# First mask group of the attention loop built early, in a reserved ring slot, with a per-half ACT/DVE mask split

A Trainium2 kernel in raw Bass, reviewed for correctness before it was run.

## The reference

~~~python
import numpy as np
import jax
import jax.numpy as jnp
def _softmax(x, axis=-1):
    return jax.nn.softmax(x, axis=axis)
def _gelu(x):
    return jax.nn.gelu(x, approximate=True)
def _silu(x):
    return jax.nn.silu(x)
def _sigmoid(x):
    return jax.nn.sigmoid(x)
def _layernorm(x, axis=-1, eps=1e-05):
    m = jnp.mean(x, axis=axis, keepdims=True)
    v = jnp.var(x, axis=axis, keepdims=True)
    return (x - m) / jnp.sqrt(v + eps)
def _scatter_add(tgt, idx, src, axis=0):
    return tgt.at[idx].add(src)
def _segment_sum(src, seg, n):
    return jax.ops.segment_sum(src, seg, n)
kernel_name = 'mk_adj_preln_d2_adj_r2_13adc2'
def setup_inputs(seed: int=0):
    np.random.seed(seed)
    _w = jnp.asarray
    def _rec_inputs():
        import jax
        import jax.numpy as jnp
        _gk = jax.random.key(seed)
        x = -0.0002928 + 1 * jax.random.normal(jax.random.fold_in(_gk, 1), (2048, 512), jnp.float32)
        _w = (1.0 + jnp.arange(2048, dtype=jnp.float32)) ** (-0.5)
        _w = _w / _w.mean()
        _pij = jnp.clip(0.00390625 * _w[:, None] * _w[None, :], 0.0, 1.0)
        _a = jax.random.uniform(jax.random.fold_in(_gk, 2), (2048, 2048)) < _pij
        _af = _a.astype(jnp.float32)
        adj = _af
        return (x, adj)
    x, adj = _rec_inputs()
    def _L0_gnn_setup():
        import jax, jax.numpy as jnp
        import numpy as np
        N = 2048
        D_IN = 512
        H = 16
        DH = D_IN // H
        ALPHA = 0.2
        MASK_VAL = -65500.0
        key = jax.random.key(seed)
        ks = jax.random.split(key, 7)
        x = jax.random.normal(ks[0], (N, D_IN), dtype=jnp.float32)
        adj = jax.random.randint(ks[1], (N, N), 0, 2).astype(jnp.float32)
        s = 1.0 / np.sqrt(D_IN)
        W_seq = jax.random.normal(ks[2], (D_IN, D_IN), dtype=jnp.float32) * s
        a1 = jax.random.normal(ks[3], (DH,), dtype=jnp.float32) / np.sqrt(DH)
        a2 = jax.random.normal(ks[4], (DH,), dtype=jnp.float32) / np.sqrt(DH)
        W_out = jax.random.normal(ks[5], (D_IN, D_IN), dtype=jnp.float32) * s
        b_out = jax.random.normal(ks[6], (D_IN,), dtype=jnp.float32) * 0.01
        return {'x': x, 'adj': adj, 'W_seq': W_seq, 'a1': a1, 'a2': a2, 'W_out': W_out, 'b_out': b_out}
    _L0_gnn_all = _L0_gnn_setup()
    _L0_gnn_in = {k: v for k, v in _L0_gnn_all.items() if k in ('W_seq', 'a1', 'a2', 'W_out', 'b_out')}
    del _L0_gnn_all
    def _L1_gnn_setup():
        import jax, jax.numpy as jnp
        import numpy as np
        NBITS = 4
        N_NODES = 4096
        IN_F = 512
        OUT_F = 512
        def _act_quant(x, alpha, b):
            n = float(2 ** b - 1)
            xd = x / alpha
            xc = jnp.minimum(xd, 1.0)
            xq = jnp.round(xc * n) / n
            return xq * alpha
        def _weight_quant(w, alpha, b):
            n = float(2 ** b - 1)
            wd = w / alpha
            wc = jnp.clip(wd, -1.0, 1.0)
            wq = jnp.round(jnp.abs(wc) * n) / n * jnp.sign(wc)
            return wq * alpha
        key = jax.random.key(seed)
        k1, k2, k3 = jax.random.split(key, 3)
        stdv = 1.0 / np.sqrt(OUT_F)
        inp = {'input': jax.random.uniform(k1, (N_NODES, IN_F), dtype=jnp.float32), 'adj': jax.random.uniform(k2, (N_NODES, N_NODES), dtype=jnp.float32), 'adj_scaling_factor': jnp.float32(2.0), 'weight': jax.random.uniform(k3, (IN_F, OUT_F), minval=-stdv, maxval=stdv, dtype=jnp.float32), 'wgt_alpha': jnp.float32(3.0), 'act_alpha': jnp.float32(1.0), 'act_alpha2': jnp.float32(1.0)}
        return inp
    _L1_gnn_all = _L1_gnn_setup()
    _L1_gnn_in = {k: v for k, v in _L1_gnn_all.items() if k in ('adj_scaling_factor', 'weight', 'wgt_alpha', 'act_alpha', 'act_alpha2')}
    del _L1_gnn_all
    return {'x': x, 'adj': adj, 'L0_gnn_W_seq': _L0_gnn_in['W_seq'], 'L0_gnn_a1': _L0_gnn_in['a1'], 'L0_gnn_a2': _L0_gnn_in['a2'], 'L0_gnn_W_out': _L0_gnn_in['W_out'], 'L0_gnn_b_out': _L0_gnn_in['b_out'], 'L1_gnn_adj_scaling_factor': _L1_gnn_in['adj_scaling_factor'], 'L1_gnn_weight': _L1_gnn_in['weight'], 'L1_gnn_wgt_alpha': _L1_gnn_in['wgt_alpha'], 'L1_gnn_act_alpha': _L1_gnn_in['act_alpha'], 'L1_gnn_act_alpha2': _L1_gnn_in['act_alpha2']}
def reference(x, adj, L0_gnn_W_seq, L0_gnn_a1, L0_gnn_a2, L0_gnn_W_out, L0_gnn_b_out, L1_gnn_adj_scaling_factor, L1_gnn_weight, L1_gnn_wgt_alpha, L1_gnn_act_alpha, L1_gnn_act_alpha2):
    import jax
    import jax.numpy as jnp
    def _L0_gnn_ref(x, adj, W_seq, a1, a2, W_out, b_out):
        import jax, jax.numpy as jnp
        import numpy as np
        N = 2048
        D_IN = 512
        H = 16
        DH = D_IN // H
        ALPHA = 0.2
        MASK_VAL = -65500.0
        seq = (x @ W_seq).reshape(N, H, DH)
        score1 = jnp.einsum('nhd,d->hn', seq, a1)
        score2 = jnp.einsum('nhd,d->hn', seq, a2)
        scores = score1[:, :, None] + score2[:, None, :]
        scores = jax.nn.leaky_relu(scores, negative_slope=ALPHA)
        scores = scores + (1.0 - adj)[None, :, :] * MASK_VAL
        attn = jax.nn.softmax(scores, axis=-1)
        hidden = jnp.einsum('hij,jhd->ihd', attn, seq).reshape(N, D_IN)
        hidden = hidden @ W_out + b_out
        return jax.nn.elu(hidden)
    def _L1_gnn_ref(input, adj, adj_scaling_factor, weight, wgt_alpha, act_alpha, act_alpha2):
        import jax, jax.numpy as jnp
        import numpy as np
        NBITS = 4
        N_NODES = 4096
        IN_F = 512
        OUT_F = 512
        def _act_quant(x, alpha, b):
            n = float(2 ** b - 1)
            xd = x / alpha
            xc = jnp.minimum(xd, 1.0)
            xq = jnp.round(xc * n) / n
            return xq * alpha
        def _weight_quant(w, alpha, b):
            n = float(2 ** b - 1)
            wd = w / alpha
            wc = jnp.clip(wd, -1.0, 1.0)
            wq = jnp.round(jnp.abs(wc) * n) / n * jnp.sign(wc)
            return wq * alpha
        bit = NBITS
        wb = bit - 1
        mean = jax.lax.stop_gradient(jnp.mean(weight))
        std = jax.lax.stop_gradient(jnp.std(weight, ddof=1))
        w_norm = (weight - mean) / std
        weight_q = _weight_quant(w_norm, wgt_alpha, wb)
        x = _act_quant(input, act_alpha, bit)
        wgt_delta = wgt_alpha / (2 ** (bit - 1) - 1)
        act_delta = act_alpha / (2 ** bit - 1)
        support = jnp.matmul(x / act_delta, weight_q / wgt_delta)
        support = support * act_delta * wgt_delta
        support = jax.nn.relu(support)
        support_q = _act_quant(support, act_alpha2, bit)
        support_delta = act_alpha2 / (2 ** bit - 1)
        output = jnp.matmul(adj / adj_scaling_factor, support_q / support_delta)
        return output * adj_scaling_factor * support_delta
    h = jnp.maximum(_layernorm(x, axis=-1), 0.0)
    x = x + _L0_gnn_ref(h, adj, L0_gnn_W_seq, L0_gnn_a1, L0_gnn_a2, L0_gnn_W_out, L0_gnn_b_out)
    h = jnp.maximum(_layernorm(x, axis=-1), 0.0)
    x = x + _L1_gnn_ref(h, adj, L1_gnn_adj_scaling_factor, L1_gnn_weight, L1_gnn_wgt_alpha, L1_gnn_act_alpha, L1_gnn_act_alpha2)
    return x
_drawn_inputs = setup_inputs
def setup_inputs(seed=0):
    import zlib
    import numpy as np
    out = dict(_drawn_inputs(seed))
    spreads = {}
    factors = {'L0_gnn_b_out': 3.284}
    for name, (base, spread) in spreads.items():
        noise = np.random.default_rng([zlib.crc32(name.encode()), seed]).standard_normal(out[name].shape)
        drawn = base * np.exp(spread * noise) if base else spread * noise
        out[name] = jnp.asarray(drawn.astype(out[name].dtype))
    for name, factor in factors.items():
        out[name] = (out[name] * factor).astype(out[name].dtype)
    return out
~~~

## The kernel before

This version passed the check below.

Parts that the change does not touch are left out, as marked.

~~~python
from contextlib import ExitStack
from types import SimpleNamespace
import concourse.bass as bass
from concourse import mybir
F32 = mybir.dt.float32
F16 = mybir.dt.float16
FP8 = mybir.dt.float8e4
U8 = mybir.dt.uint8
U32 = mybir.dt.uint32
ALU = mybir.AluOpType
ACT = mybir.ActivationFunctionType
AX_X = mybir.AxisListType.X
AX_XY = mybir.AxisListType.XY
RMAX = bass.bass_isa.ReduceOp.max
RADD = bass.bass_isa.ReduceOp.add
P = 128
SLOPE = 0.2
EPS = 1e-5
ACT_LEVELS = 15.0
WGT_LEVELS = 7.0
MAGIC = 1.5 * 2.0 ** 23
SHARP = 2.0 ** 100
# ... lines 23 to 25 left out
H_SCALE = 2.0 ** 8
W_TOP = 2.0 ** 4
V_TOP = 2.0 ** 15
DEN_TOP = 2.0 ** 8
def gat_block_kernel(nc, x, adj, w_seq, a1, a2, w_out, b_out, adj_sf, w_l1, wgt_alpha, act_alpha, act_alpha2, out):
    N, D = x.shape
    DH = a1.shape[0]
    H = D // DH
    NT = N // P
    KC = D // P
    HP = 2
    NPAIR = H // HP
    NHALF = 2
    HN = N // NHALF
    HT = HN // P
    C = DH + 1
    HC = 2 * 2 * C
    WA = D + 2 * H
    JG = 4
    UG = NT // JG
    NG = HP * UG
    RING = NHALF * UG
    BODY = 2 * NHALF
    NU = NPAIR * NHALF
    HB = 4
    XG = 2
    XT = slice(XG * JG, XG * JG + JG)
    ACT_OF = [2, 3, 3, 4, 0, 0, 4, 3]
    ACT_UNIT = sum(ACT_OF)
    assert len(ACT_OF) == NG and sum(ACT_OF[HP * XG:HP * XG + HP]) == 0 and HT == 8 and N % (4 * P) == 0
    with ExitStack() as ctx:
        def sb(name, shape, dt):
            return ctx.enter_context(nc.sbuf_tensor(name, shape, dt))
        adjT = sb("adjT", [P, NT, N], U8)
        seqh = sb("seqh", [P, NT, H, DH], F32)
        region = sb("region", [P, 16384], F32)
        vparts = sb("vparts", [P, 2, NT, HP * HC], F16)
        s1row = sb("s1row", [P, NHALF, HP, HN], F32)
        wout16 = sb("wout16", [P, KC, 2, D], F16)
        wq = sb("wq", [P, KC, D], F16)
        vtmp = sb("vtmp", [P, 2, NT, HP, C], F32)
        sums = sb("sums", [P, 2, HT, HP, 2, C], F32)
        comb = sb("comb", [P, HT, HP, C], F32)
        rden = sb("rden", [P, HT, HP], F32)
        identf = sb("identf", [P, P], F32)
        identh = sb("identh", [P, P], F16)
        brow = sb("brow", [P, D], F32)
        s12 = sb("s12", [P, NT, 2 * H], F32)
        expab = sb("expab", [P, 2, NT, H], F32)
        denab = sb("denab", [P, 2, NT, H], F32)
        uvals = sb("uvals", [P, NT, H, 2], F32)
        tmpn = sb("tmpn", [P, NT, H], F32)
        tmps = sb("tmps", [P, NT, H], F32)
        negs2 = sb("negs2", [P, 2, HP, NT], F32)
        sharp2 = sb("sharp2", [P, 2, HP, NT], F32)
        s1T = sb("s1T", [P, NT // 4, P], F32)
        maxes = sb("maxes", [P, H], F32)
        gmaxes = sb("gmaxes", [P, H], F32)
        deg = sb("deg", [P, NT], F32)
        empty = sb("empty", [P, NT], F32)
        fscale = sb("fscale", [P, NT], F32)
        par = sb("par", [P, 40], F32)
        lnst = sb("lnst", [P, 2, 6], F32)
        lnmv = sb("lnmv", [P, 2, 2], F32)
        lnve = sb("lnve", [P, 2], F32)
        lnrs = sb("lnrs", [P, 2], F32)
        lnrq = sb("lnrq", [P, 2], F32)
        lnnm = sb("lnnm", [P, 2], F32)
        def carver(start):
            at = [start]
            def carve(n):
                at[0] += n
                assert at[0] <= 16384
                return region[:, at[0] - n:at[0]]
            return carve
        masks8 = region[:].bitcast(U8).rearrange("p (s h t n) -> p s h t n", s=RING, h=HP, t=JG)
        masks = region[:].bitcast(FP8).rearrange("p (s h t n) -> p s h t n", s=RING, h=HP, t=JG)
        masksw = region[:].bitcast(U32).rearrange("p (s h t n) -> p s h t n", s=RING, h=HP, t=JG)
        adjTw = adjT[:].rearrange("p t n -> p (t n)").bitcast(U32).rearrange("p (t n) -> p t n", t=NT)
        adjT8 = adjT[:].rearrange("p t n -> p (t n)").bitcast(FP8).rearrange("p (t n) -> p t n", t=NT)
        diffw = wout16[:].rearrange("p c l n -> p (c l n)").bitcast(U32).rearrange("p (h t n) -> p h t n", h=HP, t=JG)
        diff = wout16[:].rearrange("p c l n -> p (c l n)").bitcast(FP8).rearrange("p (h t n) -> p h t n", h=HP, t=JG)
        carve = carver(0)
        adjf = carve(2 * N).rearrange("p (b n) -> p b n", b=2)
        adjb = carve(N).bitcast(F16).rearrange("p (b n) -> p b n", b=2)
        xs = carve(2 * D).rearrange("p (b n) -> p b n", b=2)
        hf = carve(2 * D).rearrange("p (b n) -> p b n", b=2)
        h16 = carve(2 * D).bitcast(F16).rearrange("p (b l n) -> p b l n", b=2, l=2)
        wseq = carve(KC * WA).rearrange("p (c n) -> p c n", c=KC)
        wseq16 = carve(KC * WA).bitcast(F16).rearrange("p (c l n) -> p c l n", c=KC, l=2)
        hT = vtmp[:].rearrange("p a t h c -> p (a t h c)")[:, 0:HB * D].bitcast(F16).rearrange(
            "p (b l c n) -> p b l c n", b=HB, l=2, c=KC)
        vflat = vparts[:].rearrange("p a b c -> p (a b c)")
        prods = [v.rearrange("p (c h d) -> p c h d", c=KC, h=H) for v in (
            vflat[:, 0:2 * KC * D].bitcast(F32), sums[:].rearrange("p a t h k c -> p (a t h k c)")[:, 0:KC * D])]
        s1flat = s1row[:].rearrange("p a b c -> p (a b c)")
        wout = s1flat[:, 0:KC * D].rearrange("p (c n) -> p c n", c=KC)
        w1raw = s1flat[:, HP * HN:HP * HN + KC * D]
# ... lines 124 to 138 left out
        bank = [ctx.enter_context(nc.psum_tensor(f"bank{i}", [P, 512], F32)) for i in range(8)]
# ... lines 140 to 143 left out
        PAR = """adj_sf wgt_alpha act_alpha act_alpha2 minus_half minus_one minus_magic one w1_sum w1_total w1_nmean
            w1_ss w1_sstot w1_var w1_rstd w1_scale r_wa r_aa r_aa2 quant_scale deltas sup_scale r_sf sf_sf out_scale
            ws_part ws_max ws_c ws_r ws_back wo_part wo_max wo_c wo_r wo_scale v_bound v_r half_magic warm z_back""".split()
        names = """wseq_in arow_in par_in w1_in wout_in brow_in const_zero const_ready
            ws_part_ready ws_max_ready ws_chain wseq_scaled wseq_high wseq_split prod0 prod1 wa_summed wa_high wa_ready
            bn_done stats_ready ve_done rstd_done rq_done nm_ready h_ready hlow_ready hTp_ready hT_ready
            seqp_ready seq_done scorep_ready score_done adj_cast empty_done adj_fixed adjp_lo adjp_hi adjT_lo adjT_hi
            w1_sum_ready w1_total_ready w1_nmean_ready w1_ss_ready w1_sstot_ready w1_scale_ready w1_chain wq_ready
            params_ready param_chain s1Tp_ready s1T_copied s1_stored
            wo_part_ready wo_max_ready wo_high wo_ready zback_ready
            maxes_ready gmax_ready negs2_ready prep_chain prep_dve prep_exp vals_ready u_ready
            s2_staged value_chain staged region_left mask_free act_masks masks_made masks_ready diff_ready
            bank_full evac_done comb_mul comb_add rden_done r_free gate
            x1_loaded hid_high hid_low hidp_ready hidT_ready zsum_ready z_ready e_ready r_ready x1_ready cbn_done
            cstats_ready cve crs crq cnm h2_ready qb_ready qTp_ready qT_ready supp_ready us_ready us_up sup_ready
            fin_full fin_done""".split()
        s = SimpleNamespace(**{n: ctx.enter_context(nc.semaphore(n)) for n in names})
        x_in = [ctx.enter_context(nc.semaphore(f"x_in{b}")) for b in range(2)]
        adj_in = [ctx.enter_context(nc.semaphore(f"adj_in{b}")) for b in range(2)]
        s1row_in = [ctx.enter_context(nc.semaphore(f"s1row_in{f}")) for f in range(NHALF)]
        out_done = [ctx.enter_context(nc.semaphore(f"out_done{b}")) for b in range(4)]
        s1_dram = nc.dram_tensor("s1_rows", (H, N), F32, kind="Internal").ap()
        def settled(eng):
            eng.sem_inc(s.gate)
        block = ctx.enter_context(nc.Block())
        A_STEPS = NT + 3
        SCORE_STEPS = [u + (4 if u < NT // 2 else 3 if u < NT - 2 else 2) for u in range(NT)]
# ... lines 171 to 173 left out
        C_STEPS = NT + 8
        EARLY = {NT + 1: [(0, 8)], NT + 2: [(1, 9)], NT + 3: [(0, 10), (2, 8)], NT + 4: [(1, 11), (3, 8)],
                 NT + 5: [(2, 12), (0, 12)], NT + 6: [(3, 13), (1, 13)], NT + 7: [(0, 14), (2, 14)]}
        @block.sync
        def _(sp):
# ... lines 179 to 193 left out
            def store_s1(c):
                sp.wait_ge(s.s1T_copied, c + 1)
                for g in range(4):
                    t = 4 * c + g
                    sp.dma_start(s1_dram[:, t * P:(t + 1) * P], s1T[2 * H * g:2 * H * g + H, c, :]).then_inc(s.s1_stored, 16)
            def row_load(f, pair):
                src = s1_dram[bass.ds(pair * HP, HP), f * HN:(f + 1) * HN]
                sp.dma_start(s1row[:, f, :, :], src.partition_broadcast(P)).then_inc(s1row_in[f], 16)
            for f in range(NHALF):
                for c in (2 * f, 2 * f + 1):
# ... lines 204 to 206 left out
            with sp.Fori(1, NPAIR) as pair:
                for f in range(NHALF):
                    sp.wait_ge(s.masks_ready, pair * (2 * NG) + (f - 1) * NG)
                    row_load(f, pair)
            sp.dma_start(brow[:], b_out.rearrange("(a n) -> a n", a=1).broadcast_to((P, D))).then_inc(s.brow_in, 16)
            sp.wait_ge(s.masks_ready, (NU - 1) * NG)
            sp.dma_start(wout, w_out.rearrange("(c p) n -> p c n", p=P)).then_inc(s.wout_in, 16)
            sp.wait_ge(s.mask_free, RING + (NU - 1) * UG)
            for c in range(4):
                sp.dma_start(x1[:, 4 * c:4 * c + 4, :],
                             x.rearrange("(t p) n -> p t n", p=P)[:, 4 * c:4 * c + 4, :]).then_inc(s.x1_loaded, 16)
            sp.wait_ge(s.masks_ready, NU * NG)
            sp.dma_start(w1raw.rearrange("p (c n) -> p c n", c=KC),
                         w_l1.rearrange("(c p) n -> p c n", p=P)).then_inc(s.w1_in, 16)
# ... lines 221 to 226 left out
        def _(pool):
# ... lines 228 to 235 left out
            pool.wait_ge(s.const_ready, 7)
            def norm_scalars(t, scale, stats, ve, rs, rq, nm):
                b = t % 2
                pool.wait_ge(stats, t + 1)
                pool.tensor_scalar(lnve[:, b:b + 1], lnmv[:, b, 1:2], EPS, scale ** -2, ALU.add, ALU.mult).then_inc(ve, 1)
                pool.wait_ge(ve, t + 1)
                pool.tensor_tensor(lnrs[:, b:b + 1], lnve[:, b:b + 1], pc("minus_half"), ALU.pow).then_inc(rs, 1)
# ... lines 243 to 293 left out
            pool.sem_inc(s.r_free)
            pool.wait_ge(s.maxes_ready, 1)
            pool.partition_all_reduce(gmaxes[:], maxes[:], P, RMAX).then_inc(s.gmax_ready, 1)
            VC = 3
            def stage_s2(pair, buf):
                heads = bass.ds(pair * HP, HP)
                pool.tensor_copy(negs2[:, buf].rearrange("p h t -> p t h"), tmpn[:, :, heads]).then_inc(s.s2_staged, 1)
                pool.tensor_copy(sharp2[:, buf].rearrange("p h t -> p t h"), tmps[:, :, heads]).then_inc(s.s2_staged, 1)
            def difference(unit, f):
                pool.wait_ge(s.masks_ready, unit * NG + HP * (XG + 1))
                if not isinstance(unit, int) or unit > 0:
                    pool.wait_ge(s.mask_free, unit * UG + (RING - UG + XG + 1))
                    settled(pool)
                for h in range(HP):
# ... lines 308 to 310 left out
                ins.then_inc(s.diff_ready, 1)
            def stage_values(pair, buf, groups):
                heads = bass.ds(pair * HP, HP)
                if groups[0] == 0 and (not isinstance(pair, int) or pair > 0):
                    pool.wait_ge(s.staged, pair * UG)
                    settled(pool)
                parts = vparts[:, buf].rearrange("p t (h a l c) -> p a l t h c", h=HP, a=2, l=2)
# ... lines 318 to 320 left out
                for g in groups:
                    tiles = slice(g * JG, (g + 1) * JG)
                    for a in range(2):
                        factor = expab[:, a, tiles, heads].unsqueeze(3).to_broadcast([P, JG, HP, DH])
                        pool.tensor_tensor(vtmp[:, a, tiles, :, 0:DH], seqh[:, tiles, heads, :], factor, ALU.mult)
                        pool.tensor_tensor(parts[:, a, 0, tiles, :, 0:DH], seqh[:, tiles, heads, :], factor,
                                           ALU.mult).then_inc(s.value_chain, 1)
                    pool.wait_ge(s.value_chain, pair * (VC * UG) + (g * VC + 2))
                    settled(pool)
                    pool.tensor_tensor(parts[:, 0, 1, tiles], vtmp[:, 0, tiles], parts[:, 0, 0, tiles],
                                       ALU.subtract).then_inc(s.value_chain, 1)
                    pool.tensor_tensor(parts[:, 1, 1, tiles], vtmp[:, 1, tiles], parts[:, 1, 0, tiles],
                                       ALU.subtract).then_inc(s.staged, 1)
            def combine(unit, pair, f, stages=(0, 1, 2)):
                heads = bass.ds(pair * HP, HP)
                if 0 in stages:
                    pool.wait_ge(s.evac_done, unit * HT + 2 * HT)
                    settled(pool)
                    pool.tensor_tensor(sums[:, f], sums[:, f],
# ... lines 340 to 346 left out
                if 2 in stages:
                    pool.wait_ge(s.rden_done, unit + 1)
                    settled(pool)
                    pool.tensor_tensor(seqh[:, f * HT:(f + 1) * HT, heads, :], comb[:, :, :, 0:DH],
                                       rden[:].unsqueeze(3).to_broadcast([P, HT, HP, DH]), ALU.mult).then_inc(s.r_free, 1)
            pool.wait_ge(s.negs2_ready, 2)
            stage_s2(0, 0)
            stage_s2(1, 1)
            pool.wait_ge(s.seq_done, NT)
            pool.wait_ge(s.vals_ready, 2)
            stage_values(0, 0, range(UG))
            difference(0, 0)
# ... lines 359 to 385 left out
            pool.wait_ge(s.w1_total_ready, 1)
            pool.tensor_scalar(pc("w1_nmean"), pc("w1_total"), -1.0 / (D * D), None, ALU.mult).then_inc(s.w1_nmean_ready, 1)
            hidden_low(0)
            hidden_low(1)
# ... lines 390 to 405 left out
        def _(act):
            for t in range(A_STEPS):
                b = t % 2
                if t < NT:
# ... lines 410 to 414 left out
                    act.activation(hf[:, b], xs[:, b, :], ACT.Relu, bias=lnnm[:, b:b + 1],
                                   scale=lnrs[:, b:b + 1]).then_inc(s.h_ready, 1)
                    if t == 1:
                        act.wait_ge(s.wseq_scaled, 1)
                        act.activation(wseq16[:, :, 0, 0:D], wseq[:, :, 0:D], ACT.Copy).then_inc(s.wseq_high, 1)
                    act.wait_ge(adj_in[b], 16 * (t // 2 + 1))
                    if t >= 2:
                        act.wait_ge(s.adjp_hi, t - 1)
                    act.activation(adjb[:, b, :], adjf[:, b, :], ACT.Copy, accum_out=deg[:, t:t + 1]).then_inc(s.adj_cast, 1)
                u = t - 1
                if 0 <= u < NT:
                    act.wait_ge(s.adjp_lo, u + 1)
                    act.activation(adjT[:, 0:8, u * P:(u + 1) * P], bank16[5], ACT.Copy, scale=float(MONE8)).then_inc(s.adjT_lo, 1)
                if t in S1T_STEPS:
                    c = S1T_STEPS.index(t)
                    act.wait_ge(s.s1Tp_ready, c + 1)
                    act.activation(s1T[:, c, :], bank[7][:, 256:256 + P], ACT.Copy).then_inc(s.s1T_copied, 1)
            act.wait_ge(s.prep_dve, 1)
            act.activation(expab[:], expab[:], ACT.Exp).then_inc(s.prep_exp, 1)
            act.wait_ge(s.prep_dve, 2)
            act.activation(uvals[:], uvals[:], ACT.Exp).then_inc(s.prep_exp, 1)
            act.activation(pc("warm"), pc("one"), ACT.Sigmoid)
            with act.Fori(0, NPAIR // 2) as body:
                for j in range(BODY):
                    w, f = j // NHALF, j % NHALF
                    unit = body * BODY + j
                    act.wait_ge(s1row_in[f], body * 32 + (16 * w + 16))
                    act.wait_ge(s.s2_staged, body * 4 + (2 * w + 2))
                    for g in range(UG):
                        if g == XG:
                            continue
                        act.wait_ge(s.mask_free, unit * UG + (g + 1))
                        settled(act)
                        for h in range(HP):
                            for jt in range(ACT_OF[g * HP + h]):
                                act.activation(masks[:, f * UG + g, h, jt, :], s1row[:, f, h, :], ACT.Sigmoid,
                                               bias=sharp2[:, w, h, g * JG + jt:g * JG + jt + 1], scale=SHARP,
                                               saturate=False).then_inc(s.act_masks, 1)
            def hidden_high(t):
                act.wait_ge(s.r_free, NU if t < HT else NU + 1)
                if t >= 2:
                    act.wait_ge(s.hidp_ready, t - 1)
                    act.wait_ge(s.hid_low, t - 1)
                act.activation(hid16[:, t % 2, 0], seqh[:, t].rearrange("p h d -> p (h d)"), ACT.Copy).then_inc(s.hid_high, 1)
            act.wait_ge(s.zback_ready, 1)
            act.wait_ge(s.mask_free, RING + (NU - 1) * UG + XG + 1)
            act.activation(wout16[:, :, 0, :], wout, ACT.Copy, scale=pc("wo_scale")).then_inc(s.wo_high, 1)
            act.wait_ge(s.w1_in, 16)
            act.activation(wqflat, w1raw, ACT.Copy, accum_out=pc("w1_sum")).then_inc(s.w1_sum_ready, 1)
            act.wait_ge(s.staged, NPAIR * UG)
            act.wait_ge(s.mask_free, RING + (NU - 2) * UG)
            hidden_high(0)
            hidden_high(1)
            act.wait_ge(s.w1_nmean_ready, 1)
            act.wait_ge(s.w1_sum_ready, 1)
            act.activation(wqflat, w1raw, ACT.Square, bias=pc("w1_nmean"), accum_out=pc("w1_ss")).then_inc(s.w1_ss_ready, 1)
            act.wait_ge(s.params_ready, 1)
            for t in range(C_STEPS):
                u = t - 3
                if 0 <= u < NT:
                    act.wait_ge(s.z_ready, u + 1)
                    if u >= 2:
                        act.wait_ge(s.x1_ready, u - 1)
                    act.activation(es[:, u % 2, :], zs[:, u % 2, :], ACT.Exp, bias=pc("one")).then_inc(s.e_ready, 1)
                u = t
                if u < NT:
# ... lines 481 to 488 left out
                if 0 <= u < NT:
                    act.wait_ge(s.supp_ready, u + 1)
                    if u >= 2:
                        act.wait_ge(s.sup_ready, u - 1)
                    act.activation(us[:, u % 2, :], bank[6 + u % 2][:], ACT.Relu, scale=pc("sup_scale")).then_inc(s.us_ready, 1)
                u = t - 8
                if 0 <= u < NT:
                    act.wait_ge(s.us_up, u + 1)
                    if u // JG == XG:
                        act.activation(supq[:, u, :], us[:, u % 2, :], ACT.Identity, bias=pc("half_magic"),
                                       scale=-0.5).then_inc(s.sup_ready, 1)
                    else:
                        act.activation(supq[:, u, :], us[:, u % 2, :], ACT.Identity, bias=pc("minus_magic")).then_inc(s.sup_ready, 1)
                u = t - 3
                if 0 <= u < NT:
# ... lines 504 to 506 left out
                    act.activation(h2[:, u % 2, :], x1[:, u, :], ACT.Relu, bias=lnnm[:, u % 2:u % 2 + 1],
                                   scale=lnrq[:, u % 2:u % 2 + 1]).then_inc(s.h2_ready, 1)
        @block.vector
        def _(dve):
# ... lines 511 to 553 left out
                dve.tensor_scalar(wqflat, w1raw, MAGIC, -MAGIC, ALU.add, ALU.add).then_inc(s.wq_ready, 1)
            def statistics(t):
                b = t % 2
                dve.wait_ge(x_in[b], 16 * (t // 2 + 1))
                dve.bn_stats(lnst[:, b, :], xs[:, b, :]).then_inc(s.bn_done, 1)
                dve.wait_ge(s.bn_done, t + 1)
                if t >= 2:
                    dve.wait_ge(s.nm_ready, t - 1)
                dve.bn_aggr(lnmv[:, b, :], lnst[:, b, :]).then_inc(s.stats_ready, 1)
            for t in range(A_STEPS):
                b = t % 2
                if t == 0:
                    statistics(0)
                if t + 1 < NT:
                    statistics(t + 1)
                if t == 0:
                    scale_weights()
                if t == 1:
                    times_a1()
                    weights_low()
                u = t - 3
                if 0 <= u < NT:
                    dve.wait_ge(s.seqp_ready, u + 1)
                    dve.tensor_scalar(seqh[:, u].rearrange("p h d -> p (h d)"), bank[2 + u % 2][:], pc("ws_back"), None,
                                      ALU.mult).then_inc(s.seq_done, 1)
                for u in score_tiles(t - 1):
                    dve.wait_ge(s.scorep_ready, u + 1)
                    dve.tensor_scalar(s12[:, u, :], bank[4 + 3 * (u % 2)][:, 0:2 * H], pc("ws_back"), None,
                                      ALU.mult).then_inc(s.score_done, 1)
                if t < NT:
                    dve.wait_ge(s.adj_cast, t + 1)
                    dve.tensor_scalar(empty[:, t:t + 1], deg[:, t:t + 1], 0.5, None, ALU.is_lt).then_inc(s.empty_done, 1)
                    dve.wait_ge(s.empty_done, t + 1)
                    dve.tensor_scalar(adjb[:, b, :], adjb[:, b, :], empty[:, t:t + 1], None, ALU.add).then_inc(s.adj_fixed, 1)
                u = t - 1
                if 0 <= u < NT:
                    dve.wait_ge(s.hTp_ready, u + 1)
                    if u >= HB:
                        dve.wait_ge(s.scorep_ready, u - HB + 1)
                    dve.tensor_copy(hT[:, u % HB].rearrange("p l c n -> p (l c) n"), bank16[u % 2]).then_inc(s.hT_ready, 1)
                    dve.wait_ge(s.adjp_hi, u + 1)
                    columns = slice(u * P, (u + 1) * P)
                    dve.tensor_scalar(adjT[:, XT, columns], bank16[6][:, 0:JG], float(TWO8), None, ALU.mult)
                    dve.tensor_scalar(adjT[:, 12:16, columns], bank16[6][:, JG:8], float(MONE8), None, ALU.mult
                                      ).then_inc(s.adjT_hi, 1)
                if t == 2:
                    score_columns(0)
                if t == 3:
                    score_columns(1)
                    split_score_columns()
            dve.sem_inc(s.evac_done, HT)
            s1 = s12[:, :, 0:H]
            s2 = s12[:, :, H:2 * H]
            dve.wait_ge(s.score_done, NT)
            dve.tensor_reduce(maxes[:], s2.rearrange("p t h -> p h t"), AX_X, ALU.max).then_inc(s.maxes_ready, 1)
            dve.tensor_scalar(tmpn[:], s2, -1.0, None, ALU.mult).then_inc(s.negs2_ready, 1)
            dve.tensor_scalar(tmps[:], s2, SHARP, None, ALU.mult).then_inc(s.negs2_ready, 1)
            dve.tensor_scalar(pc("v_bound"), pc("ws_c"), float(D), 1.0, ALU.mult, ALU.max).then_inc(s.prep_chain, 1)
            dve.wait_ge(s.gmax_ready, 1)
            s2max = gmaxes[:].unsqueeze(1).to_broadcast([P, NT, H])
            dve.tensor_tensor(expab[:, 0], s2, s2max, ALU.subtract).then_inc(s.prep_chain, 1)
            dve.tensor_tensor(tvals, s1, s2max, ALU.add).then_inc(s.prep_chain, 1)
            dve.wait_ge(s.prep_chain, 3)
            dve.tensor_scalar(expab[:, 1], expab[:, 0], SLOPE, None, ALU.mult).then_inc(s.prep_dve, 1)
            dve.tensor_scalar(uvals[:, :, :, 0], tvals, 0.0, 1.0 - SLOPE, ALU.min, ALU.mult)
            dve.tensor_scalar(uvals[:, :, :, 1], tvals, 0.0, SLOPE - 1.0, ALU.max, ALU.mult).then_inc(s.prep_dve, 1)
            dve.reciprocal(pc("v_r"), pc("v_bound")).then_inc(s.prep_chain, 1)
            dve.wait_ge(s.prep_exp, 1)
            dve.wait_ge(s.prep_chain, 4)
            dve.tensor_scalar(denab[:], expab[:], DEN_TOP, None, ALU.mult).then_inc(s.vals_ready, 1)
            dve.wait_ge(s.vals_ready, 1)
            dve.tensor_scalar(expab[:], expab[:], pc("v_r"), V_TOP, ALU.mult, ALU.mult).then_inc(s.prep_chain, 1)
            dve.wait_ge(s.prep_chain, 5)
            for ab in (expab, denab):
                dve.tensor_scalar(ab[:, 0, XT], ab[:, 0, XT], 0.5, None, ALU.mult)
                ins = dve.tensor_scalar(ab[:, 1, XT], ab[:, 1, XT], -0.5, None, ALU.mult)
            ins.then_inc(s.vals_ready, 1)
            def split_wout():
                dve.wait_ge(s.wout_in, 16)
                dve.tensor_reduce(pc("wo_part"), wout, AX_XY, ALU.max, apply_absolute_value=True).then_inc(s.wo_part_ready, 1)
                dve.wait_ge(s.wo_max_ready, 1)
                link(dve.tensor_scalar(pc("wo_c"), pc("wo_max"), 1e-30, None, ALU.max))
                link(dve.reciprocal(pc("wo_r"), pc("wo_c")))
                dve.tensor_scalar(pc("z_back"), pc("wo_c"), pc("v_bound"), DEN_TOP / (V_TOP * W_TOP), ALU.mult, ALU.mult)
                dve.tensor_scalar(pc("wo_scale"), pc("wo_r"), W_TOP, None, ALU.mult).then_inc(s.zback_ready, 1)
            def split_wout_low():
                dve.wait_ge(s.wo_high, 1)
                dve.scalar_tensor_tensor(wout16[:, :, 1, :], wout, pc("wo_scale"), wout16[:, :, 0, :], ALU.mult, ALU.subtract
                                         ).then_inc(s.wo_ready, 1)
            def layer2_scales():
                dve.wait_ge(s.params_ready, 1)
                link(dve.tensor_scalar(fscale[:], empty[:], -1.0, 1.0, ALU.mult, ALU.add))
                dve.tensor_scalar(fscale[:], fscale[:], pc("out_scale"), None, ALU.mult)
                dve.wait_ge(s.brow_in, 16)
                dve.tensor_scalar(brow[:], brow[:], -1.0, None, ALU.add)
            def own_masks(unit, w, f, g, h):
                for jt in range(ACT_OF[g * HP + h], JG):
                    dve.tensor_scalar(masks8[:, f * UG + g, h, jt, :], s1row[:, f, h, :],
                                      negs2[:, w, h, g * JG + jt:g * JG + jt + 1],
                                      float(TWO8 if g == XG else ONE8), ALU.is_ge, ALU.mult).then_inc(s.masks_made, 1)
            def adjacency(unit, f, g, h):
                n = g * HP + h
                dve.wait_ge(s.masks_made, unit * (NG * JG - ACT_UNIT) + (n + 1) * JG - sum(ACT_OF[:n + 1]))
                dve.wait_ge(s.act_masks, unit * ACT_UNIT + sum(ACT_OF[:n + 1]))
                dve.tensor_tensor(masksw[:, f * UG + g, h], masksw[:, f * UG + g, h],
                                  adjTw[:, g * JG:(g + 1) * JG, f * HN // 4:(f + 1) * HN // 4],
                                  ALU.bitwise_and).then_inc(s.masks_ready, 1)
            def evacuate(unit, f, it):
                if it < HT - 1:
                    dve.wait_ge(s.bank_full, unit * (HT - 1) + (it + 1))
                else:
                    dve.wait_ge(s.mask_free, unit * UG + (UG + RING))
                dve.tensor_reduce(sums[:, f, it].rearrange("p h a c -> p (h a) c"),
                                  bank[it][:, 0:HP * HC].rearrange("p (k l c) -> p k c l", k=HP * 2, l=2),
# ... lines 668 to 671 left out
            def unit_masks(unit, pair, w, f, evac, recip):
                dve.wait_ge(s1row_in[f], pair * 16 + 16)
                dve.wait_ge(s.s2_staged, pair * 2 + 2)
                for g in range(UG):
                    its = iter(range(HT)) if g == evac else iter(())
                    def two_evacuations():
                        for it in (next(its, None), next(its, None)):
                            if it is not None:
                                evacuate(unit - 1, 1 - f, it)
                    dve.wait_ge(s.mask_free, unit * UG + (g + 1))
                    own_masks(unit, w, f, g, 0)
                    if g == evac and (not isinstance(unit, int) or unit > 1):
                        dve.wait_ge(s.r_free, unit - 1)
                    two_evacuations()
                    if recip and f == 0 and g == XG:
                        reciprocals(unit - 2)
                    own_masks(unit, w, f, g, 1)
                    two_evacuations()
                    adjacency(unit, f, g, 0)
                    two_evacuations()
                    adjacency(unit, f, g, 1)
                    two_evacuations()
                    if recip and f == 1 and g == 0:
                        reciprocals(unit - 2)
            dve.wait_ge(s1row_in[0], 16)
            dve.wait_ge(s.s2_staged, 2)
            dve.wait_ge(s.mask_free, UG)
            for g in (0, 1):
                for h in range(HP):
                    own_masks(0, 0, 0, g, h)
            adjacency(0, 0, 0, 0)
            own_masks(0, 0, 0, XG, 0)
            adjacency(0, 0, 0, 1)
            own_masks(0, 0, 0, XG, 1)
            for g, h in ((1, 0), (1, 1), (2, 0), (2, 1)):
                adjacency(0, 0, g, h)
            for h in range(HP):
                own_masks(0, 0, 0, 3, h)
            for h in range(HP):
                adjacency(0, 0, 3, h)
            dve.wait_ge(s.prep_exp, 2)
            dve.tensor_scalar(uvals[:, :, :, 1], uvals[:, :, :, 1], -1.0, None, ALU.mult).then_inc(s.u_ready, 1)
            unit_masks(1, 0, 0, 1, UG - 2, False)
            unit_masks(2, 1, 1, 0, UG - 1, True)
            unit_masks(3, 1, 1, 1, UG - 1, True)
            with dve.Fori(1, NPAIR // 2) as body:
                for j in range(BODY):
                    unit_masks(body * BODY + j, body * 2 + j // NHALF, j // NHALF, j % NHALF, UG - 1, True)
# ... lines 720 to 727 left out
            for t in range(C_STEPS):
# ... lines 729 to 760 left out
                if 0 <= u < NT:
                    dve.wait_ge(s.qTp_ready, u + 1)
                    if u >= 2:
                        dve.wait_ge(s.supp_ready, u - 1)
                    dve.tensor_scalar(qT[:, u % 2], bank16[4 + u % 2][:, 0:KC, :], ACT_LEVELS, None, ALU.min).then_inc(s.qT_ready, 1)
                u = t - 7
                if 0 <= u < NT:
# ... lines 768 to 776 left out
        def _(pe):
            THREE = ((0, 0), (0, 1), (1, 0))
# ... lines 779 to 781 left out
            for t in range(A_STEPS):
                if t in S1T_STEPS:
                    c = S1T_STEPS.index(t)
                    pe.wait_ge(s.score_done, sum(st < t for st in SCORE_STEPS))
                    pe.transpose(bank[7][:, 256:256 + P],
                                 s12[:, 4 * c:4 * c + 4, :].rearrange("p t k -> p (t k)"), identf[:]).then_inc(s.s1Tp_ready, 1)
                u = t - 1
                if 0 <= u < NT:
# ... lines 790 to 835 left out
            with pe.Fori(0, NPAIR // 2) as body:
                for j in range(BODY):
# ... lines 838 to 840 left out
                    for g in range(UG):
                        pe.wait_ge(s.masks_ready, unit * NG + HP * (g + 1))
                        pe.wait_ge(s.staged, body * (2 * UG) + (w * UG + g + 1))
                        if g == XG:
                            pe.wait_ge(s.diff_ready, unit + 1)
                        for it in range(HT):
                            if g == 0:
                                pe.wait_ge(s.evac_done, unit * HT + (it + 1))
                            if g == 0 or it == 0:
                                settled(pe)
# ... lines 851 to 868 left out
                            if g == UG - 1 and it < HT - 1:
                                ins.then_inc(s.bank_full, 1)
                        ins.then_inc(s.mask_free, 1)
            added = [0] * NT
            def aggregate(t, upto):
# ... lines 874 to 881 left out
            for t in range(C_STEPS):
                u = t - 5
                if 0 <= u < NT:
                    pe.wait_ge(s.qb_ready, u + 1)
                    if u < 2:
                        pe.wait_ge(s.evac_done, NU * HT + 5 + u)
                    else:
                        pe.wait_ge(s.qT_ready, u - 1)
# ... lines 890 to 893 left out
                if u < NT:
                    pe.wait_ge(s.hid_low, u + 1)
                    if u < 2:
                        pe.wait_ge(s.evac_done, NU * HT + 1 + u)
                    else:
                        pe.wait_ge(s.hidT_ready, u - 1)
# ... lines 900 to 905 left out
                if 0 <= u < NT:
                    pe.wait_ge(s.qT_ready, u + 1)
                    pe.wait_ge(s.wq_ready, 1)
                    if u < 2:
                        pe.wait_ge(s.evac_done, NU * HT + 7 + u)
                    else:
                        pe.wait_ge(s.us_ready, u - 1)
# ... lines 913 to 916 left out
                if 0 <= u < NT:
                    pe.wait_ge(s.hidT_ready, u + 1)
                    if u < 2:
                        pe.wait_ge(s.evac_done, NU * HT + 3 + u)
                    else:
                        pe.wait_ge(s.z_ready, u - 1)
# ... lines 923 to 937 left out
_INS = ["x", "adj", "L0_gnn_W_seq", "L0_gnn_a1", "L0_gnn_a2", "L0_gnn_W_out", "L0_gnn_b_out",
        "L1_gnn_adj_scaling_factor", "L1_gnn_weight", "L1_gnn_wgt_alpha", "L1_gnn_act_alpha", "L1_gnn_act_alpha2"]
def kernel(**inputs):
# ... lines 941 to 945 left out
    for name in _INS:
# ... lines 947 to 950 left out
        args.append(nc.dram_tensor(f"in_{name}", a.shape, mybir.dt.from_np(a.dtype), kind="ExternalInput").ap())
    n, d = inputs["x"].shape
    args.append(nc.dram_tensor("out_x", (n, d), F32, kind="ExternalOutput").ap())
# ... lines 954 to 957 left out
~~~

## The change

The change shortens the hand-over from the projection phase to the attention loop. The projection buffers move up by one ring slot, so slot 0 is free and the masks of unit 0, group 0 can be made from a small `early2` table of the first four tiles' scores while the last projection steps drain. ScalarE makes its share at step `NT` and VectorE makes its share right after its projection loop. The ACT/DVE split is also chosen separately for each half, with semaphore counts kept per pair of units.

~~~diff
--- before.py
+++ after.py
@@ -49,11 +49,12 @@
     NU = NPAIR * NHALF
     HB = 4
     XG = 2
     XT = slice(XG * JG, XG * JG + JG)
-    ACT_OF = [2, 3, 3, 4, 0, 0, 4, 3]
-    ACT_UNIT = sum(ACT_OF)
-    assert len(ACT_OF) == NG and sum(ACT_OF[HP * XG:HP * XG + HP]) == 0 and HT == 8 and N % (4 * P) == 0
+    ACT_OF = [[2, 2, 3, 4, 0, 0, 4, 4], [3, 3, 3, 4, 0, 0, 4, 3]]
+    ACT_PAIR = sum(sum(of) for of in ACT_OF)
+    DVE_PAIR = NHALF * NG * JG - ACT_PAIR
+    assert all(len(of) == NG and sum(of[HP * XG:HP * XG + HP]) == 0 for of in ACT_OF) and HT == 8 and N % (4 * P) == 0
     with ExitStack() as ctx:
         def sb(name, shape, dt):
             return ctx.enter_context(nc.sbuf_tensor(name, shape, dt))
         adjT = sb("adjT", [P, NT, N], U8)
@@ -77,8 +78,9 @@
         tmpn = sb("tmpn", [P, NT, H], F32)
         tmps = sb("tmps", [P, NT, H], F32)
         negs2 = sb("negs2", [P, 2, HP, NT], F32)
         sharp2 = sb("sharp2", [P, 2, HP, NT], F32)
+        early2 = sb("early2", [P, 2, HP, JG], F32)
         s1T = sb("s1T", [P, NT // 4, P], F32)
         maxes = sb("maxes", [P, H], F32)
         gmaxes = sb("gmaxes", [P, H], F32)
         deg = sb("deg", [P, NT], F32)
@@ -104,9 +106,9 @@
         adjTw = adjT[:].rearrange("p t n -> p (t n)").bitcast(U32).rearrange("p (t n) -> p t n", t=NT)
         adjT8 = adjT[:].rearrange("p t n -> p (t n)").bitcast(FP8).rearrange("p (t n) -> p t n", t=NT)
         diffw = wout16[:].rearrange("p c l n -> p (c l n)").bitcast(U32).rearrange("p (h t n) -> p h t n", h=HP, t=JG)
         diff = wout16[:].rearrange("p c l n -> p (c l n)").bitcast(FP8).rearrange("p (h t n) -> p h t n", h=HP, t=JG)
-        carve = carver(0)
+        carve = carver(16384 // RING)
         adjf = carve(2 * N).rearrange("p (b n) -> p b n", b=2)
         adjb = carve(N).bitcast(F16).rearrange("p (b n) -> p b n", b=2)
         xs = carve(2 * D).rearrange("p (b n) -> p b n", b=2)
         hf = carve(2 * D).rearrange("p (b n) -> p b n", b=2)
@@ -150,9 +152,9 @@
             seqp_ready seq_done scorep_ready score_done adj_cast empty_done adj_fixed adjp_lo adjp_hi adjT_lo adjT_hi
             w1_sum_ready w1_total_ready w1_nmean_ready w1_ss_ready w1_sstot_ready w1_scale_ready w1_chain wq_ready
             params_ready param_chain s1Tp_ready s1T_copied s1_stored
             wo_part_ready wo_max_ready wo_high wo_ready zback_ready
-            maxes_ready gmax_ready negs2_ready prep_chain prep_dve prep_exp vals_ready u_ready
+            maxes_ready gmax_ready negs2_ready early_s2 prep_chain prep_dve prep_exp vals_ready u_ready
             s2_staged value_chain staged region_left mask_free act_masks masks_made masks_ready diff_ready
             bank_full evac_done comb_mul comb_add rden_done r_free gate
             x1_loaded hid_high hid_low hidp_ready hidT_ready zsum_ready z_ready e_ready r_ready x1_ready cbn_done
             cstats_ready cve crs crq cnm h2_ready qb_ready qTp_ready qT_ready supp_ready us_ready us_up sup_ready
@@ -424,8 +426,15 @@
                 u = t - 1
                 if 0 <= u < NT:
                     act.wait_ge(s.adjp_lo, u + 1)
                     act.activation(adjT[:, 0:8, u * P:(u + 1) * P], bank16[5], ACT.Copy, scale=float(MONE8)).then_inc(s.adjT_lo, 1)
+                if t == NT:
+                    act.wait_ge(s1row_in[0], 16)
+                    act.wait_ge(s.early_s2, 1)
+                    for h in range(HP):
+                        for jt in range(ACT_OF[0][h]):
+                            act.activation(masks[:, 0, h, jt, :], s1row[:, 0, h, :], ACT.Sigmoid, bias=early2[:, 1, h, jt:jt + 1],
+                                           scale=SHARP, saturate=False).then_inc(s.act_masks, 1)
                 if t in S1T_STEPS:
                     c = S1T_STEPS.index(t)
                     act.wait_ge(s.s1Tp_ready, c + 1)
                     act.activation(s1T[:, c, :], bank[7][:, 256:256 + P], ACT.Copy).then_inc(s.s1T_copied, 1)
@@ -433,24 +442,28 @@
             act.activation(expab[:], expab[:], ACT.Exp).then_inc(s.prep_exp, 1)
             act.wait_ge(s.prep_dve, 2)
             act.activation(uvals[:], uvals[:], ACT.Exp).then_inc(s.prep_exp, 1)
             act.activation(pc("warm"), pc("one"), ACT.Sigmoid)
-            with act.Fori(0, NPAIR // 2) as body:
+            def act_unit(unit, s1_count, s2_count, w, f, first=0):
+                act.wait_ge(s1row_in[f], s1_count)
+                act.wait_ge(s.s2_staged, s2_count)
+                for g in range(first, UG):
+                    if g == XG:
+                        continue
+                    act.wait_ge(s.mask_free, unit * UG + (g + 1))
+                    settled(act)
+                    for h in range(HP):
+                        for jt in range(ACT_OF[f][g * HP + h]):
+                            act.activation(masks[:, f * UG + g, h, jt, :], s1row[:, f, h, :], ACT.Sigmoid,
+                                           bias=sharp2[:, w, h, g * JG + jt:g * JG + jt + 1], scale=SHARP,
+                                           saturate=False).then_inc(s.act_masks, 1)
+            for j in range(BODY):
+                w, f = j // NHALF, j % NHALF
+                act_unit(j, 16 * w + 16, 2 * w + 2, w, f, 1 if j == 0 else 0)
+            with act.Fori(1, NPAIR // 2) as body:
                 for j in range(BODY):
                     w, f = j // NHALF, j % NHALF
-                    unit = body * BODY + j
-                    act.wait_ge(s1row_in[f], body * 32 + (16 * w + 16))
-                    act.wait_ge(s.s2_staged, body * 4 + (2 * w + 2))
-                    for g in range(UG):
-                        if g == XG:
-                            continue
-                        act.wait_ge(s.mask_free, unit * UG + (g + 1))
-                        settled(act)
-                        for h in range(HP):
-                            for jt in range(ACT_OF[g * HP + h]):
-                                act.activation(masks[:, f * UG + g, h, jt, :], s1row[:, f, h, :], ACT.Sigmoid,
-                                               bias=sharp2[:, w, h, g * JG + jt:g * JG + jt + 1], scale=SHARP,
-                                               saturate=False).then_inc(s.act_masks, 1)
+                    act_unit(body * BODY + j, body * 32 + (16 * w + 16), body * 4 + (2 * w + 2), w, f)
             def hidden_high(t):
                 act.wait_ge(s.r_free, NU if t < HT else NU + 1)
                 if t >= 2:
                     act.wait_ge(s.hidp_ready, t - 1)
@@ -559,8 +572,13 @@
                 dve.wait_ge(s.bn_done, t + 1)
                 if t >= 2:
                     dve.wait_ge(s.nm_ready, t - 1)
                 dve.bn_aggr(lnmv[:, b, :], lnst[:, b, :]).then_inc(s.stats_ready, 1)
+            def own_masks(unit, w, f, g, h, early=False):
+                for jt in range(ACT_OF[f][g * HP + h], JG):
+                    dve.tensor_scalar(masks8[:, f * UG + g, h, jt, :], s1row[:, f, h, :],
+                                      early2[:, 0, h, jt:jt + 1] if early else negs2[:, w, h, g * JG + jt:g * JG + jt + 1],
+                                      float(TWO8 if g == XG else ONE8), ALU.is_ge, ALU.mult).then_inc(s.masks_made, 1)
             for t in range(A_STEPS):
                 b = t % 2
                 if t == 0:
                     statistics(0)
@@ -579,8 +597,12 @@
                 for u in score_tiles(t - 1):
                     dve.wait_ge(s.scorep_ready, u + 1)
                     dve.tensor_scalar(s12[:, u, :], bank[4 + 3 * (u % 2)][:, 0:2 * H], pc("ws_back"), None,
                                       ALU.mult).then_inc(s.score_done, 1)
+                if t == NT - 2:
+                    s2e = s12[:, 0:JG, H:H + HP].rearrange("p t h -> p h t")
+                    dve.tensor_scalar(early2[:, 0], s2e, -1.0, None, ALU.mult)
+                    dve.tensor_scalar(early2[:, 1], s2e, SHARP, None, ALU.mult).then_inc(s.early_s2, 1)
                 if t < NT:
                     dve.wait_ge(s.adj_cast, t + 1)
                     dve.tensor_scalar(empty[:, t:t + 1], deg[:, t:t + 1], 0.5, None, ALU.is_lt).then_inc(s.empty_done, 1)
                     dve.wait_ge(s.empty_done, t + 1)
@@ -600,8 +622,10 @@
                     score_columns(0)
                 if t == 3:
                     score_columns(1)
                     split_score_columns()
+            own_masks(0, 0, 0, 0, 0, early=True)
+            own_masks(0, 0, 0, 0, 1, early=True)
             dve.sem_inc(s.evac_done, HT)
             s1 = s12[:, :, 0:H]
             s2 = s12[:, :, H:2 * H]
             dve.wait_ge(s.score_done, NT)
@@ -645,17 +669,13 @@
                 link(dve.tensor_scalar(fscale[:], empty[:], -1.0, 1.0, ALU.mult, ALU.add))
                 dve.tensor_scalar(fscale[:], fscale[:], pc("out_scale"), None, ALU.mult)
                 dve.wait_ge(s.brow_in, 16)
                 dve.tensor_scalar(brow[:], brow[:], -1.0, None, ALU.add)
-            def own_masks(unit, w, f, g, h):
-                for jt in range(ACT_OF[g * HP + h], JG):
-                    dve.tensor_scalar(masks8[:, f * UG + g, h, jt, :], s1row[:, f, h, :],
-                                      negs2[:, w, h, g * JG + jt:g * JG + jt + 1],
-                                      float(TWO8 if g == XG else ONE8), ALU.is_ge, ALU.mult).then_inc(s.masks_made, 1)
-            def adjacency(unit, f, g, h):
+            def adjacency(pair, f, g, h):
                 n = g * HP + h
-                dve.wait_ge(s.masks_made, unit * (NG * JG - ACT_UNIT) + (n + 1) * JG - sum(ACT_OF[:n + 1]))
-                dve.wait_ge(s.act_masks, unit * ACT_UNIT + sum(ACT_OF[:n + 1]))
+                acts = f * sum(ACT_OF[0]) + sum(ACT_OF[f][:n + 1])
+                dve.wait_ge(s.masks_made, pair * DVE_PAIR + (f * NG + n + 1) * JG - acts)
+                dve.wait_ge(s.act_masks, pair * ACT_PAIR + acts)
                 dve.tensor_tensor(masksw[:, f * UG + g, h], masksw[:, f * UG + g, h],
                                   adjTw[:, g * JG:(g + 1) * JG, f * HN // 4:(f + 1) * HN // 4],
                                   ALU.bitwise_and).then_inc(s.masks_ready, 1)
             def evacuate(unit, f, it):
@@ -686,24 +706,21 @@
                     if recip and f == 0 and g == XG:
                         reciprocals(unit - 2)
                     own_masks(unit, w, f, g, 1)
                     two_evacuations()
-                    adjacency(unit, f, g, 0)
+                    adjacency(pair, f, g, 0)
                     two_evacuations()
-                    adjacency(unit, f, g, 1)
+                    adjacency(pair, f, g, 1)
                     two_evacuations()
                     if recip and f == 1 and g == 0:
                         reciprocals(unit - 2)
-            dve.wait_ge(s1row_in[0], 16)
+            adjacency(0, 0, 0, 0)
+            adjacency(0, 0, 0, 1)
             dve.wait_ge(s.s2_staged, 2)
             dve.wait_ge(s.mask_free, UG)
-            for g in (0, 1):
-                for h in range(HP):
-                    own_masks(0, 0, 0, g, h)
-            adjacency(0, 0, 0, 0)
-            own_masks(0, 0, 0, XG, 0)
-            adjacency(0, 0, 0, 1)
-            own_masks(0, 0, 0, XG, 1)
+            for h in range(HP):
+                own_masks(0, 0, 0, 1, h)
+                own_masks(0, 0, 0, XG, h)
             for g, h in ((1, 0), (1, 1), (2, 0), (2, 1)):
                 adjacency(0, 0, g, h)
             for h in range(HP):
                 own_masks(0, 0, 0, 3, h)
~~~

## The check

The check is the build for the chip, then a run in the instruction-level simulator with its race detector on. The run must end, and the outputs must be finite and agree with the reference within bounds. The ways it can end:

A. it passes
B. a data race: two accesses to the same memory (SBUF, PSUM or DRAM) that nothing orders, a PSUM bank conflict among them
C. a semaphore race: a wait that different increments can meet, or an increment or clear that is not ordered with a wait and can change what the wait sees
D. deadlock or hang: instructions wait on each other for ever, whether the build finds the cycle, the simulator stops, or the run times out
E. NaN or inf turns up in an output or on the way
F. wrong values: finite, but they differ from the reference by more than the check allows
G. a read of memory that was never written or still holds another tile's data, or an access out of bounds
H. the build refuses the kernel: no space, an operand or instruction that the hardware rules do not allow, or a check of the builder such as low-precision accumulation
I. the chip stops the program with an error

## The review, before the run

Constants: NT=16, JG=4, UG=4, NG=8, RING=8, NPAIR=8, NU=16, A_STEPS=19.

**Region shift.** A ring slot is 16384/8 = 2048 words. The visible carves take 4096+2048+1024+1024+1024+2176+2176 = 13568 words. From 2048 they end at 15616, under the asserted 16384. Slot 0 is clear of them, so early masks need no `mask_free` wait. Slot 7 now holds the tail of `wseq16`, but unit 1 reaches it only at `mask_free` 8. Safe as far as shown.

**Space.** `early2` adds 64 bytes per partition. The listed tensors come to about 212,000 bytes against about 212,800 usable. Fits.

**Counts.** `ACT_OF` sums to 19 and 20, so ACT_PAIR=39 and DVE_PAIR=64-39=25 (13+12).
- Unit 0 on DVE makes 4 early masks, then 1, 4, 0 and 4.
- The `adjacency` waits on `masks_made` are 2, 4, 5, 5, 9, 13, 13, 13. Each is met by the right masks.
- ACT makes 4, 7, 0 and 8, matching the `act_masks` sums. For f=1, `acts` starts at 19. Good.
- The peeled ACT body repeats the old waits (`16 * w + 16`, `2 * w + 2`), and `Fori(1, ...)` continues them.

**`early2`.** It is written by DVE at t=14 from score tiles 0 to 3, which were done by step 8. ACT waits on `early_s2`. DVE's later reads follow its own `empty_done` waits, which a later DVE instruction raises. Ordered.

**ACT at t=16.** It waits for `s1row_in[0]`, which needs the s1 transposes of tiles 0 to 7. Those come from earlier steps, so no cycle is visible. `adjT_lo` for tile 15 precedes the early masks in ACT order, so the `act_masks` wait still covers `adjT`.

**PSUM bank 7.** ACT may copy `s1T` after its early masks, so the first four `act_masks` increments do not cover that copy. PE also waits on `staged`. That follows `vals_ready`, then `prep_exp`, which ACT raises after its projection loop. Still ordered.

**`s1row` reuse.** The next load waits for all 8 `masks_ready` of unit 0, which cover both readers.

**`s1row`, first read by DVE: least trusted place.** The writer is the sync-queue DMA in `row_load(0, 0)`, which raises `s1row_in[0]` by 16. The old DVE code had `dve.wait_ge(s1row_in[0], 16)` before any unit 0 mask. That line is deleted and nothing replaces it. `own_masks(0, 0, 0, 0, 0, early=True)` and its h=1 twin follow the loop directly. They run four `tensor_scalar` reads of `s1row[:, 0, h, :]` (jt 2 and 3 for each head).

ACT's own wait does not help here. DVE first learns of it through `act_masks` in `adjacency(0, 0, 0, 0)`, after those reads. Later group 1 and group 2 masks are therefore safe, but the early four are not.

An indirect order would have to reach DVE through its last loop waits, `seqp_ready` 16 and `scorep_ready` 16, both from PE. PE would have to wait on something ACT did after its step 16 row wait.
- `adjT_lo` of step 16 comes before that wait.
- An `s1T_copied` wait before the last score matmul would help only if the third transpose were at step 16 or later. The earliest step its scores allow is 15, and the list itself is not shown. The fourth cannot run before step 18, too late for this.

The DMA has probably landed in simulated time, so values may be right. Landing is not ordering: the Trainium skill's page "DMA: Bandwidth & Descriptors" says only the full semaphore count shows that the data has arrived. A race detector should report the DMA write of `s1row` against the DVE read.

**Numerics.** The early masks use the same thresholds and the same sigmoid as before, so no drift is expected.

Chances: A 10%, B 79%, C 2%, D 3%, E 1%, F 2%, G 2%, H 1%, I 0%.

Forecast: B

## The result

The version failed with a data race.

~~~text
RaceCondition: Single-core race (core 0)
READ(s1row) without proper synchronization with prior op WRITE(s1row) that updates s1row_in0 to 16, but this READ only waited on s1row_in0 >= 0. The prior op is SDMA packets on HWDGE queue of SP (qSPDynamicHW) engines 0,1,2,3,4,5,6,7,8,9,10,11,12,13,14,15 (#47 on engine 0).
Prior Instruction I-130 :  SP DMACopy wait:S[s1_stored]>=128 out=[dt.float32@s1row_set:[[4096, 128], [1024, 2], [1, 1024]]] in=[dt.float32@s1_rows_set:[[0, 128], [2048, 2], [1, 1024]]] queue=qSPDynamicHW mode=Copy oob_is_err=True cce_op=AluOpType.bypass single_packet=False ant_dge_precooked=True  update:S[s1row_in0]+=16
Current Instruction I-2274 : DVE TensorScalarPtr out=[dt.uint8@region_set+2048:[[65536, 128], [1, 1024]]] in=[dt.float32@s1row_set:[[4096, 128], [1, 1024]], dt.float32@early2_set+2:[[16, 128], [1, 1]], 56] op0=AluOpType.is_ge reverse0=False op1=AluOpType.mult reverse1=False apply_transpose=False is_tensor_scalar_addr=False is_scalar_tensor_tensor=False is_tensor_tensor_scan=False negate_second_output=False  update:S[masks_made]++1
~~~

## The repair

A later version passed the same check. Against the failing version:

~~~diff
--- before.py
+++ after.py
@@ -612,25 +612,27 @@
                     dve.wait_ge(s.hTp_ready, u + 1)
                     if u >= HB:
                         dve.wait_ge(s.scorep_ready, u - HB + 1)
                     dve.tensor_copy(hT[:, u % HB].rearrange("p l c n -> p (l c) n"), bank16[u % 2]).then_inc(s.hT_ready, 1)
                     dve.wait_ge(s.adjp_hi, u + 1)
                     columns = slice(u * P, (u + 1) * P)
                     dve.tensor_scalar(adjT[:, XT, columns], bank16[6][:, 0:JG], float(TWO8), None, ALU.mult)
                     dve.tensor_scalar(adjT[:, 12:16, columns], bank16[6][:, JG:8], float(MONE8), None, ALU.mult
                                       ).then_inc(s.adjT_hi, 1)
+                if t == NT + 1:
+                    dve.wait_ge(s1row_in[0], 16)
+                    for h in range(HP):
+                        own_masks(0, 0, 0, 0, h, early=True)
                 if t == 2:
                     score_columns(0)
                 if t == 3:
                     score_columns(1)
                     split_score_columns()
-            own_masks(0, 0, 0, 0, 0, early=True)
-            own_masks(0, 0, 0, 0, 1, early=True)
             dve.sem_inc(s.evac_done, HT)
             s1 = s12[:, :, 0:H]
             s2 = s12[:, :, H:2 * H]
             dve.wait_ge(s.score_done, NT)
             dve.tensor_reduce(maxes[:], s2.rearrange("p t h -> p h t"), AX_X, ALU.max).then_inc(s.maxes_ready, 1)
             dve.tensor_scalar(tmpn[:], s2, -1.0, None, ALU.mult).then_inc(s.negs2_ready, 1)
             dve.tensor_scalar(tmps[:], s2, SHARP, None, ALU.mult).then_inc(s.negs2_ready, 1)
             dve.tensor_scalar(pc("v_bound"), pc("ws_c"), float(D), 1.0, ALU.mult, ALU.max).then_inc(s.prep_chain, 1)
             dve.wait_ge(s.gmax_ready, 1)
~~~

## Which parts matter

Each of these was run through the same check:

- only the part of the repair at lines 621 to 621 (from `if t == 2:`) of the failing version: failed with a data race ("RaceCondition: Single-core race (core 0) / WRITE(region) without proper synchronization with prior op WRITE(region) which is DVE instruction #165, but this WRITE is only synchronized with DVE instructions through #163. / Prior Instruction I-2271 : DVE TensorScalarPtr wait:S[s1row_in0]>=16 out=[dt.uint8@region_set+2048:[[65536, 128], [1, 1024]]] in=[dt.float32@s1row_set:[[4096, 128], [1, 1024]], dt.float32@early2_set+2:[[16, 128], [1, 1]], 56] op0=AluOpType.is_ge reverse0=False op1=AluOpType.mult reverse1=False apply_transpose=False is_tensor_scalar_addr=")
- only the part of the repair at lines 626 to 627 (from `own_masks(0, 0, 0, 0, 0, early=True)`) of the failing version: deadlocked ("DeadlockException: Deadlock detected! / simulate(): machine quiescent with 7 timeline(s) still parked — deadlock: /   core 0 I-1436: parked on SemWait { wait: SyncWait { sync_type: semaphore, id: 213, ant_name: Some("s1row_in0"), wait_mode: sem_ge_imm, wait_value: Some(32), wait_reg: None }, receive_overhead_ns: 4 }")

## Why

The fault is a missing wait. Before the change, VectorE ran `dve.wait_ge(s1row_in[0], 16)` ahead of every unit 0 mask. The change deleted that line and put VectorE's group 0 masks, now four (three before the new split), directly behind the projection loop:

`own_masks(0, 0, 0, 0, 0, early=True)`
`own_masks(0, 0, 0, 0, 1, early=True)`

Each reads `s1row[:, f, h, :]` with f=0. The writer is the sync-queue DMA in `row_load(0, 0)`, which only announces itself through `s1row_in[0]`.

The message fits instruction by instruction.
- `ACT_OF[0][0]` is 2, so the first early VectorE mask has h=0 and jt=2. Mask rows are 1024 bytes (HN), so its output starts at 2 × 1024 = 2048. That is `region_set+2048`, with the scalar `early2_set+2`.
- The prior instruction carries `update:S[s1row_in0]+=16` and waited for `s1_stored` at 128, which is eight stores of 16, the first two chunks. It is the first row load.
- "only waited on s1row_in0 >= 0" says that no order reaches VectorE, directly or through another engine.

ScalarE's new block does wait for `s1row_in[0]` at 16. In the code shown, that knowledge first reaches VectorE through `dve.wait_ge(s.prep_exp, 1)`, since ScalarE raises `prep_exp` after its early masks, and later through `act_masks` in `adjacency(0, 0, 0, 0)`. Both stand after the four reads.

The repair has two parts. The first, at `if t == NT + 1:`, adds `dve.wait_ge(s1row_in[0], 16)` and issues both heads' early masks behind it. The second deletes the two calls after the loop. The added wait is the cure: it makes the read follow the full increment of the DMA. It does not merely quiet the checker.

The run of the added part alone agrees. The first mask now shows `wait:S[s1row_in0]>=16`, and the race on `s1row` is no longer the one reported. The printed message stops before the current instruction; by the code, what fails is the second copy of the mask, still issued after the loop. It writes the same bytes of `region` as VectorE instruction #165, while it is synchronised only through #163. So the deletion is needed because the masks were moved, not because it orders anything about `s1row`.

The run of the deletion alone deadlocked. In VectorE's code order, `adjacency(0, 0, 0, 0)` comes before the group 1 `own_masks`.
- It waits for `masks_made` ≥ 0 + (0 + 0 + 1) × 4 − 2 = 2.
- With the early masks gone, no mask precedes it, and only VectorE raises `masks_made`. VectorE therefore waits for increments that stand behind its own wait.
- The sync engine's next load of that half waits for `masks_ready` ≥ 1 × 16 − 8 = 8, which never comes, so `s1row_in[0]` stays at 16.
- In ScalarE's code, unit 2 (j=2, w=1, f=0) waits for 16 × 1 + 16 = 32. That matches the parked wait printed. The message names no engine, so ScalarE is read from the counts. VectorE's own wait for 32 stands later than the `adjacency` where it would already be stuck.

The smallest repair is `dve.wait_ge(s1row_in[0], 16)` directly above the two original calls. Not run.

Placing the masks inside the loop at step `NT + 1` is not shown to matter for correctness, because no run tried the wait after the loop. The region shift, the `early2` table, the per-half split and the new count formulas are unchanged in the passing version and have nothing to do with the fault. The evidence does not say whether the row had in fact landed when the failing read ran.

## On a chip

It could do harm: the four VectorE masks could be built from old bytes of `s1row`, which gives wrong attention masks with no error. The Trainium skill's page "DMA: Bandwidth & Descriptors" says that only the full count of 16 shows that all the data has landed, and nothing in the code holds VectorE back until then. Whether the DMA loses that race in practice is not shown, as no chip run is printed.

## The review in hindsight

The review was right, in letter and in cause. The deciding step was to compare the first VectorE read of `s1row` in the new order with the place of the old wait: "That line is deleted and nothing replaces it."

It then did the work that turns a missing line into a race. It asked whether ScalarE's own wait could cover VectorE, and found that `act_masks` is first waited on in `adjacency(0, 0, 0, 0)`, after the reads. It also tried the route through PE's last loop waits and left it open only for a third transpose at step 16 or later, because the list of steps is not printed. The tool's "only waited on s1row_in0 >= 0" shows that neither route orders the read.

It counted four early reads, jt 2 and 3 for each head, and the reported instruction is the first of them.

The remark that the DMA "has probably landed in simulated time" is not settled by any run, but the forecast did not lean on it. One small slip shows: the review says that VectorE first learns of ScalarE's wait through `act_masks`, but `dve.wait_ge(s.prep_exp, 1)` comes earlier in VectorE's code. It too stands after the four reads, so the conclusion holds.

## What to carry to other kernels

When work is moved earlier, list every wait that used to stand ahead of it and check that each still comes before the first use on that same engine, or that the reason for it is gone. A wait on another engine helps only from the point where something signalled after that wait is itself waited on. When the moved work also raises a counter, move the call rather than copy or drop it: here the duplicate raced with its own earlier write, and the omission deadlocked the consumer.
